# A change to a kernel

A Trainium2 kernel in Tile for eight cores. Each change is traced through the code before it is run; then its result is given, and at the end why.

## The reference

~~~python
import numpy as np
import jax
import jax.numpy as jnp
def _softmax(x, axis=-1):
    return jax.nn.softmax(x, axis=axis)
def _gelu(x):
    return jax.nn.gelu(x, approximate=True)
def _silu(x):
    return jax.nn.silu(x)
def _sigmoid(x):
    return jax.nn.sigmoid(x)
def _layernorm(x, axis=-1, eps=1e-05):
    m = jnp.mean(x, axis=axis, keepdims=True)
    v = jnp.var(x, axis=axis, keepdims=True)
    return (x - m) / jnp.sqrt(v + eps)
def _scatter_add(tgt, idx, src, axis=0):
    return tgt.at[idx].add(src)
def _segment_sum(src, seg, n):
    return jax.ops.segment_sum(src, seg, n)
kernel_name = 'mk_macaron_d1_jaxref_r8_658e68'
def setup_float32(seed: int=0):
    np.random.seed(seed)
    _w = jnp.asarray
    def _L0_attn_setup():
        import jax, jax.numpy as jnp
        import numpy as np
        D_MODEL = 128
        N_HEADS = 16
        HEAD_DIM = D_MODEL // N_HEADS
        SCALE = HEAD_DIM ** (-0.5)
        def apply_rotary(x):
            seq_len = x.shape[-2]
            freqs = 10000.0 ** (jnp.arange(0, HEAD_DIM, 2.0, dtype=jnp.float32) / HEAD_DIM)
            t = jnp.arange(seq_len, dtype=jnp.float32)
            angles = t[:, None] * freqs[None, :]
            sin = jnp.sin(angles)[None, None]
            cos = jnp.cos(angles)[None, None]
            x1, x2 = (x[..., ::2], x[..., 1::2])
            return jnp.concatenate([x1 * cos - x2 * sin, x2 * cos + x1 * sin], axis=-1)
        key = jax.random.key(0)
        ks = jax.random.split(key, 5)
        B, T = (2, 256)
        std = D_MODEL ** (-0.5)
        return {'x': jax.random.normal(ks[0], (B, T, D_MODEL), dtype=jnp.float32), 'qkv_w': jax.random.normal(ks[1], (D_MODEL, 3 * D_MODEL), dtype=jnp.float32) * std, 'qkv_b': jnp.zeros((3 * D_MODEL,), dtype=jnp.float32), 'out_w': jax.random.normal(ks[2], (D_MODEL, D_MODEL), dtype=jnp.float32) * std, 'out_b': jnp.zeros((D_MODEL,), dtype=jnp.float32)}
    _L0_attn_in = _L0_attn_setup()
    def _L0_ffn_setup():
        import jax, jax.numpy as jnp
        import numpy as np
        B, T, C = (4, 256, 128)
        E, F, K = (8, 256, 2)
        key = jax.random.key(0)
        k0, k1, k2, k3 = jax.random.split(key, 4)
        s = lambda d: 1.0 / np.sqrt(d)
        x = jax.random.normal(k0, (B, T, C), dtype=jnp.float32)
        Wr = jax.random.normal(k1, (E, C), dtype=jnp.float32) * s(C)
        W1 = jax.random.normal(k2, (E, 2 * F, C), dtype=jnp.float32) * s(C)
        W2 = jax.random.normal(k3, (E, C, F), dtype=jnp.float32) * s(F)
        return {'x': x, 'Wr': Wr, 'W1': W1, 'W2': W2}
    _L0_ffn_in = _L0_ffn_setup()
    _d = {'L0_attn_x': _L0_attn_in['x'], 'L0_attn_qkv_w': _L0_attn_in['qkv_w'], 'L0_attn_qkv_b': _L0_attn_in['qkv_b'], 'L0_attn_out_w': _L0_attn_in['out_w'], 'L0_attn_out_b': _L0_attn_in['out_b'], 'L0_ffn_Wr': _L0_ffn_in['Wr'], 'L0_ffn_W1': _L0_ffn_in['W1'], 'L0_ffn_W2': _L0_ffn_in['W2']}
    _x0 = _d['L0_attn_x']
    _d['L0_attn_x'] = jax.random.normal(jax.random.fold_in(jax.random.key(0), 1), (4, 1024, 128), dtype=_x0.dtype)
    del _x0
    return _d
def reference_float32(L0_attn_x, L0_attn_qkv_w, L0_attn_qkv_b, L0_attn_out_w, L0_attn_out_b, L0_ffn_Wr, L0_ffn_W1, L0_ffn_W2):
    def _L0_attn_ref(x, qkv_w, qkv_b, out_w, out_b):
        import jax, jax.numpy as jnp
        import numpy as np
        D_MODEL = 128
        N_HEADS = 16
        HEAD_DIM = D_MODEL // N_HEADS
        SCALE = HEAD_DIM ** (-0.5)
        def apply_rotary(x):
            seq_len = x.shape[-2]
            freqs = 10000.0 ** (jnp.arange(0, HEAD_DIM, 2.0, dtype=jnp.float32) / HEAD_DIM)
            t = jnp.arange(seq_len, dtype=jnp.float32)
            angles = t[:, None] * freqs[None, :]
            sin = jnp.sin(angles)[None, None]
            cos = jnp.cos(angles)[None, None]
            x1, x2 = (x[..., ::2], x[..., 1::2])
            return jnp.concatenate([x1 * cos - x2 * sin, x2 * cos + x1 * sin], axis=-1)
        B, T, D = x.shape
        qkv = x @ qkv_w + qkv_b
        q, k, v = jnp.split(qkv, 3, axis=-1)
        def to_heads(a):
            return a.reshape(B, T, N_HEADS, HEAD_DIM).transpose(0, 2, 1, 3)
        q, k, v = (to_heads(q), to_heads(k), to_heads(v))
        q = apply_rotary(q)
        k = apply_rotary(k)
        scores = jnp.einsum('bhqd,bhkd->bhqk', q, k) * SCALE
        weights = jax.nn.softmax(scores, axis=-1)
        attn = jnp.einsum('bhqk,bhkd->bhqd', weights, v)
        attn = attn.transpose(0, 2, 1, 3).reshape(B, T, D)
        return attn @ out_w + out_b
    def _L0_ffn_ref(x, Wr, W1, W2):
        import jax, jax.numpy as jnp
        import numpy as np
        B, T, C = (4, 256, 128)
        E, F, K = (8, 256, 2)
        Bb, Tt, Cc = x.shape
        flat = x.reshape(-1, Cc)
        N = flat.shape[0]
        logits = flat @ Wr.T
        weights, ids = jax.lax.top_k(logits, K)
        weights = jax.nn.softmax(weights, axis=-1)
        rows = jnp.arange(N)[:, None]
        router_weights = jnp.zeros((N, E), dtype=flat.dtype).at[rows, ids].add(weights)
        h = jnp.einsum('nc,efc->nef', flat, W1)
        val, gate = (h[..., :F], h[..., F:])
        act = val * jax.nn.silu(gate)
        expert_outputs = jnp.einsum('nef,ecf->nec', act, W2)
        out = jnp.einsum('nec,ne->nc', expert_outputs, router_weights)
        return out.reshape(Bb, Tt, Cc)
    x = L0_attn_x
    x = x + 0.5 * _L0_ffn_ref(_layernorm(x, axis=-1), L0_ffn_Wr, L0_ffn_W1, L0_ffn_W2)
    x = x + _L0_attn_ref(_layernorm(x, axis=-1), L0_attn_qkv_w, L0_attn_qkv_b, L0_attn_out_w, L0_attn_out_b)
    x = x + 0.5 * _L0_ffn_ref(_layernorm(x, axis=-1), L0_ffn_Wr, L0_ffn_W1, L0_ffn_W2)
    return x
_drawn_inputs = setup_float32
def setup_float32(seed=0):
    import zlib
    import numpy as np
    out = dict(_drawn_inputs(seed))
    spreads = {'L0_attn_qkv_b': (0.0, 0.1), 'L0_attn_out_b': (0.0, 0.1)}
    factors = {}
    for name, (base, spread) in spreads.items():
        noise = np.random.default_rng([zlib.crc32(name.encode()), seed]).standard_normal(out[name].shape)
        drawn = base * np.exp(spread * noise) if base else spread * noise
        out[name] = jnp.asarray(drawn.astype(out[name].dtype))
    for name, factor in factors.items():
        out[name] = (out[name] * factor).astype(out[name].dtype)
    return out
def setup_inputs():
    return {k: jnp.asarray(v).astype(jnp.bfloat16) for k, v in setup_float32(0).items()}
def reference(**inputs):
    out = reference_float32(**{k: v.astype(jnp.float32) for k, v in inputs.items()})
    return jax.tree.map(lambda v: v.astype(jnp.bfloat16), out)
~~~

## The kernel

This version passes the check below.

~~~python
from contextlib import ExitStack
import numpy as np
import ml_dtypes
import concourse.bass as bass
import concourse.tile as tile
from concourse import mybir
from concourse.libnrt import (
    TRN2_NUM_CORES_PER_NODE,
    PhysicalAddress,
    get_dma_mask_from_physical,
    logical_to_physical_core_id,
)
from concourse.kernels.custom_comms.operand import DstId, remote_transfer
AF = mybir.ActivationFunctionType
ALU = mybir.AluOpType
BF = mybir.dt.bfloat16
F32 = mybir.dt.float32
I32 = mybir.dt.int32
NODE = TRN2_NUM_CORES_PER_NODE
GROUP = [list(range(8))]
SCALE = 8.0 ** -0.5
def input_shard_spec():
    return {"L0_attn_x": (("core_a", "core_b"), "hbm", None)}
def host_consts():
    f32 = np.float32
    freqs = np.array([1.0, 10.0, 100.0, 1000.0], f32)
    t = np.arange(1024, dtype=f32)
    ang = (t[:, None] * freqs[None, :]).astype(f32).astype(np.float64)
    cos, sin = np.cos(ang), np.sin(ang)
    tab = np.zeros((2, 128, 2, 512), f32)
    for half in range(2):
        tok = half * 512 + (4 * np.arange(128)[None, :] + np.arange(4)[:, None]).reshape(-1)
        for p in range(128):
            s, i = (p % 8) // 4, p % 4
            tab[half, p, 0] = cos[tok, i]
            tab[half, p, 1] = sin[tok, i] * (-1.0 if s == 0 else 1.0)
    ident = np.eye(128).astype(ml_dtypes.bfloat16)
    mask = np.zeros((128, 16), f32)
    for p in range(128):
        mask[p, p // 8] = 1.0
    return tab, ident, mask
def phys_of(arm, rank):
    first = arm.logical - arm.logical % 8
    return logical_to_physical_core_id(first + rank, arm.node_id_4, trn_type="TRN2")
def kernel(tc, ins, outs):
    nc = tc.nc
    out = outs[0]
    x = ins["L0_attn_x"]
    qkv_w, qkv_b = ins["L0_attn_qkv_w"], ins["L0_attn_qkv_b"]
    out_w, out_b = ins["L0_attn_out_w"], ins["L0_attn_out_b"]
    wr, w1, w2 = ins["L0_ffn_Wr"], ins["L0_ffn_W1"], ins["L0_ffn_W2"]
    tab_np, ident_np, mask_np = host_consts()
    tab_d = nc.inline_tensor(tab_np, name="ropetab")
    ident_d = nc.inline_tensor(ident_np, name="ident")
    mask_d = nc.inline_tensor(mask_np, name="hmask")
    pid = nc.sync.partition_id()
    same = all(
        logical_to_physical_core_id(k, 0, trn_type="TRN2") == logical_to_physical_core_id(k, 1, trn_type="TRN2")
        for k in range(NODE)
    )
    n_arms = NODE if same else 4 * NODE
    QG = [(0, 0, 2), (1, 0, 1), (1, 1, 1)]
    with ExitStack() as st:
        cp = st.enter_context(tc.sbuf_pool(name="const", bufs=1))
        wp = st.enter_context(tc.sbuf_pool(name="work", bufs=2))
        cur = {}
        last_sil = []
        def psum_phase(wide, misc, chain=0):
            if "st" in cur:
                cur["st"].close()
            cur["st"] = ExitStack()
            cur["ps"] = cur["st"].enter_context(tc.psum_pool(name="ps", bufs=1, reuse_waits="tile"))
            cur["wide"], cur["misc"], cur["chain"] = wide, misc, chain
        def slot2(shape, dt):
            return cur["ps"].tile(shape, dt, name="s", bufs=cur["wide"])
        def slot(shape, dt):
            return cur["ps"].tile(shape, dt, name="m", bufs=cur["misc"])
        def cslot(shape, dt):
            if cur["chain"]:
                return cur["ps"].tile(shape, dt, name="c", bufs=cur["chain"])
            return slot(shape, dt)
        yp = st.enter_context(tc.psum_pool(name="yp", bufs=1, reuse_waits="tile"))
        psum_phase(0, 4, 2)
        xb = cp.tile([128, 4, 128], BF, name="xb")
        nc.sync.dma_start(out=xb[:], in_=x[0].rearrange("(p t) c -> p t c", t=4))
        ident = cp.tile([128, 128], BF, name="ident")
        nc.scalar.dma_start(out=ident[:], in_=ident_d[:, :])
        wrn = cp.tile([8, 128], BF, name="wrn")
        nc.scalar.dma_start(out=wrn[:], in_=wr[:, :])
        w1T = [cp.tile([128, 2, 2, 2, 128], BF, name=f"w1T{k}") for k in range(4)]
        w2T = [[cp.tile([128, 4, 128], BF, name=f"w2T{k}{b}") for b in range(2)] for k in range(2)]
        w1f = w1.rearrange("e f c -> (e f) c")
        w2f = w2.rearrange("e c f -> (e c) f")
        def load_w1(k):
            nc.sync.dma_start_transpose(
                out=w1T[k][:].rearrange("p e v b f -> p (e v b f)"), in_=w1f[k * 1024 : (k + 1) * 1024, :]
            )
        def load_w2(k):
            for b in range(2):
                nc.sync.dma_start_transpose(
                    out=w2T[k][b][:].rearrange("p e c -> p (e c)"), in_=w2f[k * 512 : (k + 1) * 512, b * 128 : (b + 1) * 128]
                )
        load_w1(0)
        load_w2(0)
        load_w1(1)
        load_w1(2)
        load_w2(1)
        load_w1(3)
        wqkv = cp.tile([128, 384], BF, name="wqkv")
        nc.gpsimd.dma_start(out=wqkv[:], in_=qkv_w[:, :])
        brow = cp.tile([1, 512], BF, name="brow")
        nc.gpsimd.dma_start(out=brow[:, 0:384], in_=qkv_b[None, :])
        nc.gpsimd.dma_start(out=brow[:, 384:512], in_=out_b[None, :])
        tab = cp.tile([128, 2, 512], F32, name="tab")
        nc.sync.dma_start(out=tab[:], in_=tab_d[bass.ds(pid % 2, 1), :, :, :].rearrange("o p a n -> p (o a) n"))
        hmask = cp.tile([128, 16], F32, name="hmask")
        nc.gpsimd.dma_start(out=hmask[:], in_=mask_d[:, :])
        wo = cp.tile([128, 128], BF, name="wo")
        nc.gpsimd.dma_start(out=wo[:], in_=out_w[:, :])
        def w1s(e, v, b):
            return w1T[e // 2][:, e % 2, v, b, :]
        def w2s(e, b):
            return w2T[e // 4][b][:, e % 4, :]
        epst = cp.tile([128, 1], F32, name="epst")
        nc.vector.memset(epst[:], 1e-5)
        ones = cp.tile([1, 128], BF, name="ones")
        nc.vector.memset(ones[:], 1.0)
        zeros = cp.tile([128, 512], BF, name="zeros")
        nc.vector.memset(zeros[:], 0.0)
        wrT = cp.tile([128, 8], BF, name="wrT")
        x1 = [cp.tile([128, 2, 128], F32, name=f"x1_{g}") for g in range(2)]
        x2 = [cp.tile([128, nt, 128], F32, name=f"x2_{q}") for q, (_, _, nt) in enumerate(QG)]
        res = [cp.tile([128, nt, 128], BF, name=f"res{q}") for q, (_, _, nt) in enumerate(QG)]
        gath = [cp.tile([128, 8, nt * 128], BF, name=f"gath{q}") for q, (_, _, nt) in enumerate(QG)]
        KT = [[cp.tile([128, 256], BF, name=f"KT{s}{g}") for g in range(2)] for s in range(2)]
        VA = [[cp.tile([128, 2, 16, 9], BF, name=f"VA{s}{g}") for g in range(2)] for s in range(2)]
        Qm = [cp.tile([128, 16, 256], BF, name=f"Qm{g}") for g in range(2)]
        o_n = [cp.tile([128, nt, 128], BF, name=f"o_n{q}") for q, (_, _, nt) in enumerate(QG)]
        for g in range(2):
            nc.gpsimd.memset(VA[0][g][:], 1.0)
        identq = cp.tile([128, 2, 128], BF, name="identq")
        for i in range(2):
            nc.vector.tensor_scalar(out=identq[:, i, :], in0=ident[:], scalar1=0.25 / (1 + i), scalar2=None, op0=ALU.mult)
        def warm(k, tag):
            w = (cur["ps"] if tag == "w" else yp).tile([128, 256], F32, name=tag)
            for _ in range(k):
                nc.tensor.matmul(w[:], lhsT=zeros[:, 0:128], rhs=zeros[:, 0:256], start=True, stop=True)
        def act_table(func, after):
            d = wp.tile([1, 1], F32, name="dummy")
            nc.scalar.activation(d[:], after, func)
        def rsqrt(var, nt, how):
            r = wp.tile([128, nt], F32, name="rs_r")
            if how == "act":
                nc.scalar.activation(r[:], var, AF.Sqrt, bias=epst[:], scale=1.0)
                act_table(AF.Silu, r[0:1, 0:1])
                r2 = wp.tile([128, nt], F32, name="rs_r2")
                nc.vector.reciprocal(out=r2[:], in_=r[:])
                return r2
            eng = nc.gpsimd if how == "pool" else nc.vector
            v = wp.tile([128, nt], F32, name="rs_v")
            eng.tensor_scalar(out=v[:], in0=var, scalar1=1e-5, scalar2=None, op0=ALU.add)
            eng.tensor_scalar(
                out=r[:].bitcast(I32), in0=v[:].bitcast(I32), scalar1=-0.5, scalar2=float(0x5F1FFFF9), op0=ALU.mult, op1=ALU.add
            )
            for c0, c1 in ((-0.703952253, 1.68191391), (-0.5, 1.5)):
                a = wp.tile([128, nt], F32, name="rs_a")
                r2 = wp.tile([128, nt], F32, name="rs_r2")
                eng.tensor_mul(out=a[:], in0=r[:], in1=r[:])
                if how == "pool":
                    eng.tensor_mul(out=a[:], in0=a[:], in1=v[:])
                    eng.tensor_scalar(out=a[:], in0=a[:], scalar1=c0, scalar2=c1, op0=ALU.mult, op1=ALU.add)
                    eng.tensor_mul(out=r2[:], in0=a[:], in1=r[:])
                else:
                    eng.scalar_tensor_tensor(out=a[:], in0=a[:], scalar=c0, in1=v[:], op0=ALU.mult, op1=ALU.mult)
                    eng.scalar_tensor_tensor(out=r2[:], in0=a[:], scalar=c1, in1=r[:], op0=ALU.add, op1=ALU.mult)
                r = r2
            return r
        def layernorm_T(src, nt, name, how):
            stats = wp.tile([128, nt, 6], F32, name="stats")
            mv = wp.tile([128, nt, 2], F32, name="mv")
            for t in range(nt):
                nc.vector.bn_stats(out=stats[:, t, :], in_=src(t))
            for t in range(nt):
                nc.vector.bn_aggr(out=mv[:, t, :], in_=stats[:, t, :])
            r = rsqrt(mv[:, :, 1], nt, how)
            outs_ = []
            w = min(nt, 2)
            for g in range(nt // w):
                xn = wp.tile([128, w, 128], BF, name="xn")
                pt = cslot([128, w * 128], BF)
                for i in range(w):
                    t = w * g + i
                    nc.vector.tensor_scalar(
                        out=xn[:, i, :], in0=src(t), scalar1=mv[:, t, 0:1], scalar2=r[:, t : t + 1],
                        op0=ALU.subtract, op1=ALU.mult,
                    )
                    nc.tensor.transpose(pt[:, i * 128 : (i + 1) * 128], xn[:, i, :], ident[:])
                xnT = wp.tile([128, w * 128], BF, name=f"xnT{name}", bufs=2)
                nc.vector.tensor_copy(out=xnT[:], in_=pt[:])
                outs_.append(xnT)
            return outs_
        def router(xnTs, nt):
            lg = cslot([128, nt, 8], F32)
            for t in range(nt):
                nc.tensor.matmul(
                    lg[:, t, :], lhsT=xnTs[t // 2][:, (t % 2) * 128 : (t % 2) * 128 + 128], rhs=wrT[:], start=True, stop=True
                )
            top = wp.tile([128, nt, 8], F32, name="top")
            for t in range(nt):
                nc.vector.max(out=top[:, t, :], in_=lg[:, t, :])
            ssum = wp.tile([128, nt], F32, name="ssum")
            nc.vector.tensor_add(out=ssum[:], in0=top[:, :, 0], in1=top[:, :, 1])
            th = wp.tile([128, nt, 8], F32, name="th")
            nc.vector.scalar_tensor_tensor(
                out=th[:], in0=lg[:], scalar=2.0, in1=ssum[:, :, None].to_broadcast([128, nt, 8]),
                op0=ALU.mult, op1=ALU.subtract,
            )
            nc.scalar.activation(th[:], th[:], AF.Tanh, scale=0.5)
            mask = wp.tile([128, nt, 8], F32, name="mask")
            nc.vector.tensor_tensor(out=mask[:], in0=lg[:], in1=top[:, :, 1:2].to_broadcast([128, nt, 8]), op=ALU.is_ge)
            rw = wp.tile([128, nt, 8], BF, name="rw", bufs=3)
            nc.vector.scalar_tensor_tensor(out=rw[:], in0=th[:], scalar=1.0, in1=mask[:], op0=ALU.add, op1=ALU.mult)
            return rw
        def ffn(xnT, nt, rw, resid, ytag, native, path, box, cs):
            n = nt * 128
            epk = 512 // n
            y = yp.tile([128, nt, 128], F32, name=ytag)
            if resid is not None:
                nc.tensor.matmul(y[:], lhsT=ident[:], rhs=resid, start=True, stop=False, skip_group_check=True)
            else:
                nc.tensor.matmul(
                    y[:].rearrange("p t c -> p (t c)"), lhsT=zeros[:, 0:128], rhs=zeros[:, 0:n], start=True, stop=False,
                    skip_group_check=True,
                )
            nk = 8 // epk
            xs = [wp.tile([128, epk, n], BF, name=f"xs{k}") for k in range(nk)]
            def scale_x(k):
                rwb = (cslot if cs else slot)([128, epk, n], F32)
                for i in range(epk):
                    e = epk * k + i
                    for t in range(nt):
                        nc.tensor.matmul(
                            rwb[:, i, t * 128 : (t + 1) * 128], lhsT=rw(t, e).to_broadcast([128, 128]),
                            rhs=identq[:, 0 if native(e) else 1, :], start=True, stop=True,
                        )
                xb2 = xnT[:, None, :].to_broadcast([128, epk, n])
                if path[k] == "pool":
                    rws = wp.tile([128, epk, n], BF, name="rws", bufs=4)
                    nc.scalar.copy(out=rws[:], in_=rwb[:])
                    nc.gpsimd.tensor_tensor(out=xs[k][:], in0=rws[:], in1=xb2, op=ALU.mult)
                else:
                    nc.vector.tensor_tensor(out=xs[k][:], in0=rwb[:], in1=xb2, op=ALU.mult)
            def hidden(e, bs):
                nb = len(bs)
                gv = slot([128, 2, nb, n], F32)
                for i, b in enumerate(bs):
                    nc.tensor.matmul(gv[:, 0, i, :], lhsT=w1s(e, 1, b), rhs=xnT[:], start=True, stop=True)
                for i, b in enumerate(bs):
                    nc.tensor.matmul(gv[:, 1, i, :], lhsT=w1s(e, 0, b), rhs=xs[e // epk][:, e % epk, :], start=True, stop=True)
                act = wp.tile([128, nb, n], BF, name="act", bufs=4)
                sil = wp.tile([128, nb, n], BF, name="sil", bufs=4)
                if native(e):
                    nc.scalar.activation(sil[:], gv[:, 0], AF.Silu)
                    last_sil.append(sil)
                else:
                    tg = wp.tile([128, nb, n], F32, name="tg", bufs=4)
                    nc.scalar.activation(tg[:], gv[:, 0], AF.Tanh, scale=0.5)
                    nc.vector.scalar_tensor_tensor(out=sil[:], in0=tg[:], scalar=1.0, in1=gv[:, 0], op0=ALU.add, op1=ALU.mult)
                nc.vector.tensor_mul(out=act[:], in0=gv[:, 1], in1=sil[:])
                return act
            def down(e, bs, act):
                for i, b in enumerate(bs):
                    for t in range(nt):
                        nc.tensor.matmul(
                            y[:, t, :], lhsT=act[:, i, t * 128 : (t + 1) * 128], rhs=w2s(e, b),
                            start=False, stop=(e == 7 and b == 1), skip_group_check=True,
                        )
            pre = nk if cs else 2
            for k in range(pre):
                scale_x(k)
            yield
            prev = []
            for u in range(16 // (3 - nt)):
                e, bs = (u // 2, [u % 2]) if nt == 2 else (u, [0, 1])
                prev.append((e, bs, hidden(e, bs)))
                if len(prev) > 2:
                    down(*prev.pop(0))
                yield
                if u in (1, 5) and pre < nk:
                    scale_x(pre)
                    pre += 1
                    yield
            for p in prev:
                down(*p)
            box.append(y)
            yield
        def drain(gen):
            for _ in gen:
                pass
        wab = cp.tile([128, 2, 2, 16, 2, 4], BF, name="wab")
        bab = cp.tile([128, 4], F32, name="bab")
        browp = cp.tile([1, 2, 2, 16, 2, 4], BF, name="browp")
        def prep_qkv():
            for j in range(2):
                src = wqkv[:, 128 * j : 128 * j + 128].rearrange("c (h i s) -> c h s i", i=4, s=2)
                nc.gpsimd.tensor_copy(out=wab[:, j, 0], in_=src)
                for s in range(2):
                    nc.gpsimd.tensor_copy(out=wab[:, j, 1, :, s, :], in_=src[:, :, 1 - s, :])
            for j in range(2):
                src = brow[:, 128 * j : 128 * j + 128].rearrange("c (h i s) -> c h s i", i=4, s=2)
                nc.gpsimd.tensor_copy(out=browp[:, j, 0], in_=src)
                for s in range(2):
                    nc.gpsimd.tensor_copy(out=browp[:, j, 1, :, s, :], in_=src[:, :, 1 - s, :])
            pb = cslot([128, 4], F32)
            for j in range(4):
                nc.tensor.matmul(
                    pb[:, j : j + 1], lhsT=browp[:, j // 2, j % 2].rearrange("c h s i -> c (h s i)"), rhs=ones[0:1, 0:1],
                    start=True, stop=True,
                )
            nc.vector.tensor_copy(out=bab[:], in_=pb[:])
        qrs = [cp.tile([128, 256], BF, name=f"qr{g}") for g in range(2)]
        def mask_q(grp, heads):
            for h in heads:
                nc.vector.tensor_scalar(
                    out=Qm[grp][:, h, :], in0=qrs[grp][:], scalar1=hmask[:, h : h + 1], scalar2=None, op0=ALU.mult
                )
        def spread_q(grp, heads):
            for h in heads:
                nc.sync.dma_start(out=Qm[grp][8 * h : 8 * h + 8, h, :], in_=qrs[grp][8 * h : 8 * h + 8, :])
        def qkv(grp, y):
            (layer,) = layernorm_T(lambda t: y[:, t, :], 2, "2", "pool" if grp == 0 else "dve")
            nc.scalar.copy(out=x1[grp][:], in_=y[:])
            yield
            cols = slice(grp * 256, grp * 256 + 256)
            for j in (1, 0):
                pp = cslot([128, 2, 256], F32)
                ab = []
                for k in range(2):
                    nc.tensor.matmul(
                        pp[:, k, :], lhsT=wab[:, j, k].rearrange("c h s i -> c (h s i)"), rhs=layer[:], start=True, stop=True
                    )
                for k in range(2):
                    tt = wp.tile([128, 256], F32, name=f"ab{k}")
                    nc.vector.scalar_tensor_tensor(
                        out=tt[:], in0=pp[:, k, :], scalar=bab[:, 2 * j + k : 2 * j + k + 1], in1=tab[:, k, cols],
                        op0=ALU.add, op1=ALU.mult,
                    )
                    ab.append(tt)
                if j == 1:
                    nc.vector.tensor_add(out=KT[0][grp][:], in0=ab[0][:], in1=ab[1][:])
                else:
                    qr = qrs[grp]
                    nc.vector.tensor_add(out=qr[:], in0=ab[0][:], in1=ab[1][:])
                    if grp == 0:
                        mask_q(0, range(6))
                        spread_q(0, range(6, 16))
                    else:
                        spread_q(1, range(16))
                    vps = cslot([128, 2, 128], F32)
                    for t in range(2):
                        nc.tensor.matmul(vps[:, t, :], lhsT=ones[:], rhs=brow[:, 256:384], start=True, stop=False)
                        nc.tensor.matmul(vps[:, t, :], lhsT=layer[:, t * 128 : (t + 1) * 128], rhs=wqkv[:, 256:384], start=False, stop=True)
                    nc.scalar.copy(out=VA[0][grp][:, :, :, 0:8], in_=vps[:].rearrange("p t (h d) -> p t h d", d=8))
                yield
        def exchange(grp):
            kd, vd = KT[1][grp], VA[1][grp]
            with tc.collective(replica_groups=GROUP, shared_outs=[kd[:], vd[:]], sems=1, alternate_barrier_sems=True) as cc:
                for arm in tc.SwitchCoreId([mybir.EngineType.Pool], n=n_arms):
                    r = arm.logical % 8
                    dst = phys_of(arm, r ^ 1)
                    pa = PhysicalAddress.from_phys(dst)
                    mask = get_dma_mask_from_physical(arm.pa.phys, dst)
                    to = [DstId(rid=pa.rid, pnc=pa.pnc)]
                    m1 = sum(1 << b for b in [b for b in range(16) if mask >> b & 1][0::2])
                    m2 = mask & ~m1
                    cc.remote_dma_fused([
                        remote_transfer(dst_ids=to, dma_engine_mask=m1, remote_sem=cc.sems[0].sem, src=KT[0][grp][:], dst=kd[:]),
                        remote_transfer(
                            dst_ids=to, dma_engine_mask=m2, remote_sem=cc.sems[0].sem,
                            src=VA[0][grp][:].rearrange("p t h d -> p (t h d)"), dst=vd[:].rearrange("p t h d -> p (t h d)"),
                        ),
                    ])
                    nrecv = bin(mask).count("1")
                cc.wait_inc(cc.sems[0], nrecv, acquire=[kd[:], vd[:]])
        def gather(grp):
            gt = gath[grp]
            with tc.collective(replica_groups=GROUP, shared_outs=[gt[:]], sems=1, alternate_barrier_sems=True) as cc:
                for arm in tc.SwitchCoreId([mybir.EngineType.Pool], n=n_arms):
                    r = arm.logical % 8
                    dst = phys_of(arm, 0)
                    pa = PhysicalAddress.from_phys(dst)
                    mask = get_dma_mask_from_physical(arm.pa.phys, dst)
                    bits = [b for b in range(16) if mask >> b & 1]
                    use = sum(1 << b for b in bits[:8])
                    cc.remote_dma_fused([
                        remote_transfer(
                            dst_ids=[DstId(rid=pa.rid, pnc=pa.pnc)], dma_engine_mask=use, remote_sem=cc.sems[0].sem,
                            src=res[grp][:].rearrange("p t c -> p (t c)"), dst=gt[:, r, :],
                        )
                    ])
                    if r == 0:
                        cc.wait_inc(cc.sems[0], 64, acquire=[gt[:]])
        accs = {}
        def start_acc(q):
            nt = QG[q][2]
            accs[q] = yp.tile([128, nt, 16, 9], F32, name="a")
            nc.tensor.matmul(
                accs[q][:].rearrange("p q h d -> p (q h d)"), lhsT=zeros[:, 0:128], rhs=zeros[:, 0 : nt * 144],
                start=True, stop=False, skip_group_check=True,
            )
        def attn_chunks(q, blocks):
            return [(q, kts, hp, last) for (kts, last) in blocks for hp in range(8)]
        def scores(ch):
            q, kts, hp, last = ch
            grp, t0, nt = QG[q]
            n = nt * 128
            sp = slot2([128, 2, len(kts), n], F32)
            for k, (s, kg, kt) in enumerate(kts):
                for i in range(2):
                    nc.tensor.matmul(
                        sp[:, i, k, :], lhsT=KT[s][kg][:, kt * 128 : kt * 128 + 128],
                        rhs=Qm[grp][:, 2 * hp + i, t0 * 128 : t0 * 128 + n], start=True, stop=True,
                    )
            return sp
        def expo(sp):
            p = wp.tile([128, 2, 512], BF, name="p", bufs=4)
            nc.scalar.activation(p[:], sp[:].rearrange("p i k n -> p i (k n)"), AF.Exp, scale=SCALE)
            return p
        def pv(ch, p):
            q, kts, hp, last = ch
            nt = QG[q][2]
            for i in range(2):
                h = 2 * hp + i
                for k, (s, kg, kt) in enumerate(kts):
                    for qt in range(nt):
                        c = (k * nt + qt) * 128
                        nc.tensor.matmul(
                            accs[q][:, qt, h, :], lhsT=p[:, i, c : c + 128],
                            rhs=VA[s][kg][:, kt, h, :], start=False, stop=(last and k == len(kts) - 1), skip_group_check=True,
                        )
        def normalise(q):
            a = accs[q]
            nt = QG[q][2]
            rc = wp.tile([128, nt, 16], F32, name="rc")
            nc.vector.reciprocal(out=rc[:], in_=a[:, :, :, 8])
            nc.vector.tensor_mul(
                out=o_n[q][:].rearrange("p q (h d) -> p (q h) d", d=8),
                in0=a[:].rearrange("p q h d -> p (q h) d")[:, :, 0:8],
                in1=rc[:].rearrange("p q h -> p (q h)")[:, :, None].to_broadcast([128, nt * 16, 8]),
            )
        def run_attention(chunks, bg):
            ss = {0: scores(chunks[0]), 1: scores(chunks[1])}
            if chunks[0][0] not in accs:
                start_acc(chunks[0][0])
            for i, ch in enumerate(chunks):
                p = expo(ss.pop(i))
                if i + 2 < len(chunks):
                    ss[i + 2] = scores(chunks[i + 2])
                if bg is not None:
                    next(bg, None)
                pv(ch, p)
        def out_proj(q):
            grp, t0, nt = QG[q]
            ap = cslot([128, nt, 128], F32)
            nc.tensor.matmul(
                ap[:], lhsT=ones[:], rhs=brow[:, None, 384:512].to_broadcast([1, nt, 128]), start=True, stop=False,
                skip_group_check=True,
            )
            pt = cslot([128, nt * 128], BF)
            for t in range(nt):
                nc.tensor.transpose(pt[:, t * 128 : (t + 1) * 128], o_n[q][:, t, :], ident[:])
            oT = wp.tile([128, nt * 128], BF, name="oT")
            nc.vector.tensor_copy(out=oT[:], in_=pt[:])
            for t in range(nt):
                nc.tensor.matmul(
                    ap[:, t, :], lhsT=oT[:, t * 128 : (t + 1) * 128], rhs=wo[:], start=False, stop=True, skip_group_check=True
                )
            nc.vector.tensor_add(out=x2[q][:], in0=ap[:], in1=x1[grp][:, t0 : t0 + nt, :])
        def back(q, ytag, native, box=None):
            nt = QG[q][2]
            out_proj(q)
            yield
            (xnT,) = layernorm_T(lambda t: x2[q][:, t, :], nt, "3", "dve")
            yield
            rw = router([xnT], nt)
            yield
            box = []
            yield from ffn(xnT, nt, lambda t, e: rw[:, t, e : e + 1], None, ytag, lambda e: native, ["dve"] * 4, box, False)
            nc.vector.tensor_add(out=res[q][:], in0=box[0][:], in1=x2[q][:])
            yield
        for g in range(2):
            nc.gpsimd.memset(Qm[g][:].bitcast(F32), 0.0)
        xn1 = layernorm_T(lambda t: xb[:, t, :], 4, "1", "act")
        pt = cslot([128, 8], BF)
        nc.tensor.transpose(pt[:], wrn[:], ident[0:8, 0:8])
        nc.vector.tensor_copy(out=wrT[:], in_=pt[:])
        rw1 = router(xn1, 4)
        boxes = [[], []]
        drain(ffn(
            xn1[0], 2, lambda t, e: rw1[:, t, e : e + 1], xb[:, 0:2, :], "a", lambda e: True, ["dve", "dve", "pool", "pool"],
            boxes[0], False,
        ))
        warm(60, "y")
        def front1():
            yield from ffn(
                xn1[1], 2, lambda t, e: rw1[:, 2 + t, e : e + 1], xb[:, 2:4, :], "y", lambda e: e < 4, ["pool"] * 4, boxes[1], True
            )
            yield from qkv(1, boxes[1][0])
            exchange(1)
            yield
        bg = front1()
        next(bg)
        prep_qkv()
        drain(qkv(0, boxes[0][0]))
        exchange(0)
        for _ in range(8):
            next(bg)
        act_table(AF.Exp, last_sil[-1][0:1, 0, 0:1])
        def kts(*blocks):
            return [(s, kg, kt) for s, kg in blocks for kt in range(2)]
        psum_phase(2, 2)
        run_attention(attn_chunks(0, [(kts((0, 0)), False), (kts((1, 0)), False)]), bg)
        drain(bg)
        run_attention(attn_chunks(0, [(kts((0, 1)), False), (kts((1, 1)), True)]), None)
        normalise(0)
        def backs():
            yield from back(0, "y", False)
            gather(0)
            yield
            yield from back(1, "y", False)
            gather(1)
            yield
        every = [(kts((0, 0), (0, 1)), False), (kts((1, 0), (1, 1)), True)]
        bg = backs()
        run_attention(attn_chunks(1, every), bg)
        normalise(1)
        run_attention(attn_chunks(2, every), bg)
        normalise(2)
        psum_phase(0, 3, 2)
        tail = back(2, "a", True)
        for _ in range(3):
            next(tail)
            next(bg, None)
        drain(bg)
        drain(tail)
        gather(2)
        warm(40, "w")
        cur["st"].close()
        ov = out.rearrange("b (h p t) c -> p (b h) (t c)", h=2, t=4)
        with tc.If(pid == 0):
            for q, (grp, t0, nt) in enumerate(QG):
                c = (2 * grp + t0) * 128
                nc.sync.dma_start(out=ov[:, :, c : c + nt * 128], in_=gath[q][:])
~~~

## The check

Each version is built for the chip and then run in the instruction-level simulator with its race detector on. The run must end, and the outputs must be finite and agree with the reference within bounds. A version can fail by a data race, a semaphore race, a deadlock, NaN or inf, wrong values, a read of memory that it has not written, or a refusal by the build. The simulator fills memory that was never written with NaN and refuses most reads of bytes that still belong to an earlier tile. Tile gives a tile its slot at its first write; tiles of one tag take their slots in the order in which the code first writes them, while other ready work may be reordered; a deadlock over slots is found when the kernel is built.

## Change 1, to the kernel above

~~~diff
--- before.py
+++ after.py
@@ -63,7 +63,7 @@
     with ExitStack() as st:
         cp = st.enter_context(tc.sbuf_pool(name="const", bufs=1))
         wp = st.enter_context(tc.sbuf_pool(name="work", bufs=2))
-        cur = {}
+        cur = {"alt": False, "flip": False}
         last_sil = []
         def psum_phase(wide, misc, chain=0):
             if "st" in cur:
@@ -74,8 +74,14 @@
         def slot2(shape, dt):
             return cur["ps"].tile(shape, dt, name="s", bufs=cur["wide"])
         def slot(shape, dt):
+            if cur["alt"]:
+                cur["flip"] = not cur["flip"]
+                if cur["flip"]:
+                    return slot2(shape, dt)
             return cur["ps"].tile(shape, dt, name="m", bufs=cur["misc"])
         def cslot(shape, dt):
+            if cur["alt"]:
+                return slot2(shape, dt)
             if cur["chain"]:
                 return cur["ps"].tile(shape, dt, name="c", bufs=cur["chain"])
             return slot(shape, dt)
@@ -311,6 +317,7 @@
                 nc.gpsimd.tensor_copy(out=browp[:, j, 0], in_=src)
                 for s in range(2):
                     nc.gpsimd.tensor_copy(out=browp[:, j, 1, :, s, :], in_=src[:, :, 1 - s, :])
+        def prep_bias():
             pb = cslot([128, 4], F32)
             for j in range(4):
                 nc.tensor.matmul(
@@ -448,7 +455,7 @@
                 in0=a[:].rearrange("p q h d -> p (q h) d")[:, :, 0:8],
                 in1=rc[:].rearrange("p q h -> p (q h)")[:, :, None].to_broadcast([128, nt * 16, 8]),
             )
-        def run_attention(chunks, bg):
+        def run_attention(chunks, bg, steps):
             ss = {0: scores(chunks[0]), 1: scores(chunks[1])}
             if chunks[0][0] not in accs:
                 start_acc(chunks[0][0])
@@ -456,7 +463,7 @@
                 p = expo(ss.pop(i))
                 if i + 2 < len(chunks):
                     ss[i + 2] = scores(chunks[i + 2])
-                if bg is not None:
+                for _ in range(steps):
                     next(bg, None)
                 pv(ch, p)
         def out_proj(q):
@@ -480,7 +487,7 @@
             nt = QG[q][2]
             out_proj(q)
             yield
-            (xnT,) = layernorm_T(lambda t: x2[q][:, t, :], nt, "3", "dve")
+            (xnT,) = layernorm_T(lambda t: x2[q][:, t, :], nt, "3", "act" if native else "dve")
             yield
             rw = router([xnT], nt)
             yield
@@ -488,8 +495,8 @@
             yield from ffn(xnT, nt, lambda t, e: rw[:, t, e : e + 1], None, ytag, lambda e: native, ["dve"] * 4, box, False)
             nc.vector.tensor_add(out=res[q][:], in0=box[0][:], in1=x2[q][:])
             yield
-        for g in range(2):
-            nc.gpsimd.memset(Qm[g][:].bitcast(F32), 0.0)
+        prep_qkv()
+        nc.gpsimd.memset(Qm[0][:].bitcast(F32), 0.0)
         xn1 = layernorm_T(lambda t: xb[:, t, :], 4, "1", "act")
         pt = cslot([128, 8], BF)
         nc.tensor.transpose(pt[:], wrn[:], ident[0:8, 0:8])
@@ -510,7 +517,8 @@
             yield
         bg = front1()
         next(bg)
-        prep_qkv()
+        nc.gpsimd.memset(Qm[1][:].bitcast(F32), 0.0)
+        prep_bias()
         drain(qkv(0, boxes[0][0]))
         exchange(0)
         for _ in range(8):
@@ -519,9 +527,9 @@
         def kts(*blocks):
             return [(s, kg, kt) for s, kg in blocks for kt in range(2)]
         psum_phase(2, 2)
-        run_attention(attn_chunks(0, [(kts((0, 0)), False), (kts((1, 0)), False)]), bg)
+        run_attention(attn_chunks(0, [(kts((0, 0)), False), (kts((1, 0)), False)]), bg, 2)
         drain(bg)
-        run_attention(attn_chunks(0, [(kts((0, 1)), False), (kts((1, 1)), True)]), None)
+        run_attention(attn_chunks(0, [(kts((0, 1)), False), (kts((1, 1)), True)]), None, 0)
         normalise(0)
         def backs():
             yield from back(0, "y", False)
@@ -532,19 +540,15 @@
             yield
         every = [(kts((0, 0), (0, 1)), False), (kts((1, 0), (1, 1)), True)]
         bg = backs()
-        run_attention(attn_chunks(1, every), bg)
+        run_attention(attn_chunks(1, every), bg, 2)
         normalise(1)
-        run_attention(attn_chunks(2, every), bg)
+        run_attention(attn_chunks(2, every), bg, 2)
         normalise(2)
-        psum_phase(0, 3, 2)
-        tail = back(2, "a", True)
-        for _ in range(3):
-            next(tail)
-            next(bg, None)
         drain(bg)
-        drain(tail)
+        cur["alt"] = True
+        drain(back(2, "a", True))
         gather(2)
-        warm(40, "w")
+        warm(64, "y")
         cur["st"].close()
         ov = out.rearrange("b (h p t) c -> p (b h) (t c)", h=2, t=4)
         with tc.If(pid == 0):
~~~

### Trace

1. The hunks, in order.
   - `cur` gains the keys `alt` and `flip`, both False.
   - `slot` and `cslot` may return a tile of tag "s" when `alt` is set. "s" and "m" are the PSUM tags of the third phase.
   - `prep_qkv` is cut in two, and the `pb`/`bab` part becomes `prep_bias`.
   - `run_attention` takes `steps` and calls `next(bg, None)` that many times per chunk.
   - `back` uses the "act" rsqrt when `native` is set.
   - `prep_qkv()` and the memset of `Qm[0]` come before layernorm 1. The memset of `Qm[1]` and `prep_bias()` come after `next(bg)`.
   - The three runs that have a generator get steps 2, and the run with None gets 0.
   - The tail loses `psum_phase(0, 3, 2)` and the interleaving. `alt` is set, `back(2)` is drained, and the warm tile moves to "y" of `yp`.

2. Banks. After `psum_phase(2, 2)`, "s" holds `[128, 2, ...]` F32 tiles of 2 x 512 x 4 = 4096 bytes, which is two banks; two buffers take four banks. "m" takes two banks. `yp` holds "a" and "y", one bank each: `accs[0]` is 2 x 16 x 9 x 4 = 1152 bytes and `y` is at most 1024. The sum is 4 + 2 + 2 = 8 banks of eight. The tail opens no new pool and so adds nothing.

3. Tail slots under `alt`. Could "s" run short in `out_proj(2)`? `ap` and then `pt` are both "s" tiles, and there are two buffers. The last score tiles were read by `expo` before the tail, so both come free; `pt` is released by the copy into `oT`, and `ap` by the add into `x2[2]`. The layernorm `pt`, `lg`, then `rwb` and `gv` follow, each with its readers behind it. In `hidden`, `gv` for nt = 1 is [128, 2, 2, 128] F32 = 2048 bytes, one bank. The question closes.

4. Tag "a" in the tail. `accs[2]` has its readers in `normalise(2)`, which is written before `back(2, "a", True)`, and bufs = 1 only makes the new `y` follow them. `warm(64, "y")` takes "y" after `drain(bg)`, when `back(1)`'s add has read it. Closed.

5. "act" rsqrt in `back(2)`. `nc.scalar.activation(r[:], var, AF.Sqrt, bias=epst[:], scale=1.0)` reads `epst`, which was memset at the top; `act_table` reads `r`. The same branch serves layernorm 1 with nt = 4, here with nt = 1. All operands are in SBUF and legal for ScalarE and VectorE.

6. `prep_qkv` early. It reads `wqkv` and `brow`, both loaded by gpsimd DMAs written above it, and writes `wab` and `browp`. These are GpSimd copies between SBUF tiles, so no PSUM is touched. `prep_bias` reads `browp` and `ones` and writes `pb` while chain = 2 still holds, then `bab`. The first reader of `bab` is `qkv(0)`, which comes later. Closed.

7. `Qm` memsets. `Qm[0]` is cleared before `qkv(0)` calls `mask_q(0, range(6))` and `spread_q`. `Qm[1]` is cleared after the first `next(bg)`. Does that first step already reach `spread_q(1, ...)`? `front1` first yields inside `ffn` after its four `scale_x` calls, far before `qkv(1, ...)`. The memset is written first, so Tile orders the later DMA behind it.

8. First run with steps 2. `front1` has ffn yields 1 + 16 + 1 = 18 (cs is True, so pre = 4 = nk and there are no extra yields), three from `qkv` and one after `exchange(1)`: 22. One next plus eight are consumed before the run, leaving 13. Sixteen chunks give 32 nexts, so the generator ends at i = 6 and later calls return None. Chunks of this run read only `KT[s][0]`, `VA[s][0]` and `Qm[0]`, which `qkv(0)` and `exchange(0)` wrote. The run with steps 0 never calls `next` on None. Both are fine.

9. Second generator with steps 2. `attn_chunks(1, every)` has two blocks x 8 = 16 chunks, so 32 nexts of `backs()`. Does the generator run past what has been produced by then? `out_proj(0)` needs `o_n[0]`, which `normalise(0)` wrote before the run. Count `back(0, "y", False)`, nt = 2: one yield after `out_proj`, one after the layernorm, one after the router, giving 3. In `ffn`, n = 256, epk = 512 // 256 = 2, nk = 4, pre = 2: one yield before the loop, 16 // (3 - 2) = 16 in the loop, two extra at u = 1 and u = 5, and one after the last `down`, giving 20. One more follows the add into `res[0]`. Total 24. Next 25 does `gather(0)` and yields.

10. Next 26 therefore enters `yield from back(1, "y", False)` and runs `out_proj(1)`. Nexts 1 and 2 fall in i = 0; nexts 25 and 26 fall in i = 12. So `out_proj(1)` is written at chunk 12 of 16. Its line is `nc.tensor.transpose(pt[:, t * 128 : (t + 1) * 128], o_n[q][:, t, :], ident[:])` with q = 1. Who has written `o_n[1]`? The only writer of `o_n[q]` is `normalise`, through `out=o_n[q][:].rearrange(...)`, and `normalise(1)` stands after `run_attention(attn_chunks(1, every), bg, 2)` returns. Chunks 12 to 15 have not even had their `pv` by then. No memset of `o_n` exists.

11. Could Tile reorder the later write ahead of the read? It derives dependencies from the order in which instructions are written, so the later `normalise(1)` is a write after that read and cannot supply it. Nexts 27 to 32 go on: `x2[1]`, its layernorm, the router and the start of the ffn, all derived from the unwritten `o_n[1]`.

12. Check that the old version did not meet this. With one step per chunk, run 1 gives 16 nexts, which end inside `back(0)`'s ffn. Next 26 falls in run 2, after `normalise(1)`. So the doubled step count is what moves the read ahead of its producer. `back(2)` is still after `normalise(2)`.

13. Weighing. Slots, banks, moved preparation and the tail all close. Step 10 is certain on every schedule: a const tile is read by a transpose before any instruction has written it. Nothing earlier fails. The forecast is a read of never-written memory; if that read were let through, it would carry NaN onward, but the read itself comes first.

Verdict before the run: it reads memory that it has not written, or goes out of bounds (chance of passing: 3 in 100).

### Result

The version produced NaN or inf.

~~~text
concourse.bass_interp.WorkerFailure: Worker process crashed during simulation: 1 (exit code 1), 2 (exit code 1), 3 (exit code 1), 4 (exit code 1), 5 (exit code 1), 6 (exit code 1), 7 (exit code 1), 8 (exit code 1)
Worker 1 raised bass_rust.NonfiniteError: m_3454 has 16384 nan elements, 100%
(The other workers' errors are in this exception's `raised`, and on stderr.)
~~~

## Trying a fix

Step 10 found this fault. `m_3454` is a tile of tag "m", and 16384 elements are 128 x 128, the size of `pt` in `out_proj(1)`: likely the transpose output, wholly NaN from the unwritten `o_n[1]`. One generator per `q`, the second created after `normalise(1)`, keeps steps 2.

~~~diff
--- before.py
+++ after.py
@@ -532,15 +532,13 @@
         run_attention(attn_chunks(0, [(kts((0, 1)), False), (kts((1, 1)), True)]), None, 0)
         normalise(0)
-        def backs():
-            yield from back(0, "y", False)
-            gather(0)
-            yield
-            yield from back(1, "y", False)
-            gather(1)
+        def backs(q):
+            yield from back(q, "y", False)
+            gather(q)
             yield
         every = [(kts((0, 0), (0, 1)), False), (kts((1, 0), (1, 1)), True)]
-        bg = backs()
+        bg = backs(0)
         run_attention(attn_chunks(1, every), bg, 2)
         normalise(1)
+        bg = backs(1)
         run_attention(attn_chunks(2, every), bg, 2)
         normalise(2)
~~~

`backs(0)` ends after its 25 yields, within the 32 nexts of its run, so `gather(0)` is written and no step reaches `o_n[1]`. `backs(1)` has 3 + 10 + 1 + 1 = 15 yields and fits its own 32 nexts, all after `normalise(1)`. No slot or bank is added and the order of collectives stays. What remains is the changed tail, which the first failure hid: alternating "s" and "m" tiles, each with its readers written before reuse. Chance of passing: 87 in 100.

The patched version passed the check.

The pass bears out the cause: with one generator per `q`, `out_proj(1)` is traced after `normalise(1)`. The patched version was not run on a chip. The patch cures the fault and keeps the doubled steps; calls 26 to 32 of the run over `attn_chunks(1, every)` now write no instruction. `bg = backs(1)` discards what is left of `backs(0)`, nothing at steps 2; with fewer than 25 calls, a `drain(bg)` would be needed before it.

## Why change 1 failed

The rule comes from the code's order: a write written later cannot supply an earlier read, and Tile keeps that order. Before the change, only the count of one step per chunk protected `o_n[1]`; no line tied `back(1)` to `normalise(1)`. On a chip there would be harm too (not run): `out_proj(1)` would use leftover SBUF bytes instead of the attention output, and these reach `res[1]` and the output.

The trace in hindsight. Step 10 decided it, on the counts of step 9. The counts of steps 8 and 9 recount correctly, and step 12's account of the earlier kernel also holds.

Two statements are false. Step 1 calls "s" and "m" "the PSUM tags of the third phase"; `psum_phase(2, 2)` is the second, after `psum_phase(0, 4, 2)`. Step 11 puts `x2[1]` among nexts 27 to 32; the add that writes it is the last statement of `out_proj(1)`, so it belongs to call 26. Step 13 is right that the read comes before the NaN spreads, but its forecast of what the check would report missed: the simulator let the read through, and the message is a NonfiniteError.

The patched version changes only which generator runs `back(1)` and where it starts, so its pass settles that the doubts closed in steps 2 to 7 do not fail this check.

To carry over. When a change alters how many steps a background generator gets per loop trip, recount its yields and check that each tile its later stages read is written, in code order, before the call that reads it.
